# A change to a kernel

A Trainium2 kernel in raw Bass. Each change is traced through the code before it is run; then its result is given, and at the end why.

## The inputs

The reference program's inputs, by name, type and shape:

~~~text
L0_attn_x: float32 [4, 1024, 1024]
L0_attn_Wq: float32 [1024, 1024]
L0_attn_Wk: float32 [256, 1024]
L0_attn_Wv: float32 [256, 1024]
L0_attn_Wo: float32 [1024, 1024]
L0_ffn_in_gamma: float32 [1024]
L0_ffn_in_beta: float32 [1024]
L0_ffn_agg_w: float32 [1024, 1024]
L0_ffn_agg_b: float32 [1024]
L0_ffn_pn_gamma: float32 [1024]
L0_ffn_pn_beta: float32 [1024]
L0_ffn_d1_w: float32 [1024, 4096]
L0_ffn_d1_b: float32 [4096]
L0_ffn_d2_w: float32 [4096, 1024]
L0_ffn_d2_b: float32 [1024]
L0_ffn_bc_w: float32 [1024, 1024]
L0_ffn_bc_b: float32 [1024]
L0_ffn_gate_w: float32 [1024, 1024]
L0_ffn_gate_b: float32 [1024]
L0_ffn_out_gamma: float32 [1024]
L0_ffn_out_beta: float32 [1024]
~~~

## The kernel

This version passes the check below. Parts that the changes do not touch are left out, as marked.

~~~python
from contextlib import ExitStack
import concourse.bass as bass
from concourse import mybir
F32 = mybir.dt.float32
F32R = mybir.dt.float32r
ACT = mybir.ActivationFunctionType
ALU = mybir.AluOpType
AX = mybir.AxisListType
P = 128
B, T, C = 4, 1024, 1024
HEADS, KV, HS = 16, 4, 64
WINDOW, SINK = 512, 4
HID = 4096
KB = C // P
TB = T // P
HB = HID // P
BANK = 512
WB = WINDOW // P
WIDE = (WB + 1) * P
NEG = -3.0e38
SCALE = HS ** -0.5
# ... lines 22 to 29 left out
COLS = 32
# ... lines 31 to 39 left out
class LayerNormStats:
    def __init__(self, stats_done, var_done, rstd_done, eps_added, wait_over):
        self.wait_over = wait_over
        self.stats_done, self.var_done = stats_done, var_done
        self.rstd_done, self.eps_added = rstd_done, eps_added
def ln_statistics(dve, ln, n, src, rows, st, mv):
    for half in range(2):
        last = dve.bn_stats(st[0:rows, half, :], src[:, half * BANK:(half + 1) * BANK])
    last.then_inc(ln.stats_done, 1)
    dve.wait_ge(ln.stats_done, n + 1)
    dve.sem_inc(ln.wait_over, 1)
    dve.bn_aggr(mv[0:rows, :], st[0:rows, :, :]).then_inc(ln.var_done, 1)
def ln_rstd(pool, ln, n, mv, rstd, rows, eps, minus_half):
    pool.wait_ge(ln.var_done, n + 1)
    pool.tensor_tensor(rstd[0:rows, 1:2], mv[0:rows, 1:2], eps[0:rows, :], ALU.add).then_inc(ln.eps_added, 1)
    pool.wait_ge(ln.eps_added, n + 1)
    pool.tensor_tensor(rstd[0:rows, 0:1], rstd[0:rows, 1:2], minus_half[0:rows, :],
                       ALU.pow).then_inc(ln.rstd_done, 1)
def ln_apply(dve, ln, n, dst, src, mv, rstd, rows):
    dve.wait_ge(ln.rstd_done, n + 1)
    return dve.tensor_scalar(dst, src, mv[0:rows, 0:1], rstd[0:rows, 0:1], ALU.subtract, ALU.mult)
# ... lines 61 to 91 left out
def attend(nc, shared, y_stored, WT, Y, BC, XS, x, gate_w, Wq, Wk, Wv, in_gamma, in_beta, agg_w, agg_b, pn_gamma, pn_beta, d1_w, d1_b, d2_w, d2_b,
           bc_w, bc_b):
    with ExitStack() as ctx:
        def sb(name, shape, dt=F32):
            return ctx.enter_context(nc.sbuf_tensor(name, shape, dt))
        def ps(name, cols):
            return ctx.enter_context(nc.psum_tensor(name, [P, cols], F32))
        def sem(name):
            return ctx.enter_context(nc.semaphore(name))
        WIDTH = WIDE + SINK
        SINKS = GROUP * SINK
        x_hi, x_lo, w, ident = shared
        k_hi = sb("k_hi", [P, K_TILES, TB, P + SINK], F32R)
        k_lo = sb("k_lo", [P, K_TILES, TB, P + SINK], F32R)
        v = sb("v", [P, 3, TB, 2, HS])
        q = sb("q", [P, GROUP, T], F32R)
        q_hi, q_lo = q[:, 0:GROUP // 2, :], q[:, GROUP // 2:GROUP, :]
        probs = sb("probs", [P, 2 * GROUP, WIDTH])
        xn = [sb(f"xn{t}", [P, C])[:, :] for t in range(2)]
        pt = sb("pt", [P, PT_SLOTS, GROUP, P])
        mask = sb("mask", [P, WIDTH])
        mask4 = sb("mask4", [P, WIDE])
        y = [sb(f"y{n}", [P, 2 * P]) for n in range(2)]
        neg_max, row_sum, inv_sum = (sb(n, [P, 2 * GROUP]) for n in ("neg_max", "row_sum", "inv_sum"))
        fold = sb("fold", [P, 2, B])
        st = [sb(f"st{s}", [P, 2, 6]) for s in range(2)]
        mv = [sb(f"mv{s}", [P, 2]) for s in range(2)]
        rstd = [sb(f"rstd{s}", [P, 2]) for s in range(2)]
        eps_x, eps_ffn, minus_half = sb("eps_x", [P, 1]), sb("eps_ffn", [P, 1]), sb("minus_half", [P, 1])
        fw = [sb(f"fw{s}", [P, 4 * BANK]) for s in range(2)]
        rows = sb("rows", [P, BANK])
        small_rows = sb("small_rows", [P, C + KV * HS])
        thought = small_rows[0:B, 0:C]
        t_rows = small_rows[COLS:COLS + B, 0:C]
        bias_rows = small_rows[64:64 + B, 0:C]
        pt_sink = [small_rows[96:96 + SINKS, BANK * n:BANK * n + BANK].rearrange("p (h q) -> p h q", h=GROUP)
                   for n in range(2)]
        v_sink = small_rows[96:96 + SINKS, C:C + KV * HS].rearrange("p (g d) -> p g d", d=HS)
        own_head = sb("own_head", [SINKS, GROUP])
        sink_cols = [sb(f"sink_cols{n}", [P, GROUP, SINK]) for n in range(2)]
        affine = sb("affine", [P, 4, KB])
        d1_bias_rows = sb("d1_bias_rows", [P, HB, B])
        h_pre = sb("h_pre", [P, HB, B])
        cols = sb("cols", [P, HB * B + COLS - B])
        cols_view = cols[:, 0:HB * B].rearrange("p (k b) -> p k b", b=B)
        probs_flat, pt_flat = probs[:, :, :].rearrange("p s n -> p (s n)"), pt[:, :, :, :].rearrange("p s h q -> p (s h q)")
        first_raw = [probs_flat[:, C * i:C * i + C] for i in range(5)]
        first_x = xn + [pt_flat[:, C * i:C * i + C] for i in range(3)]
        vec_rows = y[0][0:4 * KB + HB, 0:P]
# ... lines 141 to 143 left out
        f_ps = o_ps
        f_cols = f_ps[:, 0:KB * B]
        small_loaded, bias_loaded, last_loaded = sem("small_loaded"), sem("bias_loaded"), sem("last_loaded")
        x_loaded = [sem(f"x_loaded{s}") for s in range(2)]
        first_x_loaded = [sem(f"first_x{s}") for s in range(5)]
        first_raw_loaded = [sem(f"first_raw{s}") for s in range(5)]
        raw_loaded = [sem(f"raw_loaded{s}") for s in range(2)]
        w_loaded = [sem(f"w_loaded{s}") for s in range(2)]
        kw_loaded = sem("kw_loaded")
        w_stored = [sem(f"w_stored{s}") for s in range(3)]
        vec_turned, vec_ready = sem("vec_turned"), sem("vec_ready")
        fw_loaded = [sem(f"fw_loaded{s}") for s in range(2)]
        raw_gate_loaded = [sem(f"raw_gate{n}") for n in range(2)]
        gate_high, gate_split, ahead_loaded = sem("gate_high"), sem("gate_split"), sem("ahead_loaded")
        bc_stored, xs_stored = sem("bc_stored"), sem("xs_stored")
# ... lines 159 to 164 stand in the diff
        x_full, x_high, x_taken = sem("x_full"), sem("x_high"), sem("x_taken")
        scores_ready, masked, exp_done = sem("scores_ready"), sem("masked"), sem("exp_done")
        inv_ready, normed = sem("inv_ready"), sem("normed")
        turned, pt_ready, pv_done, y_ready = sem("turned"), sem("pt_ready"), sem("pv_done"), sem("y_ready")
        fw_used, rows_ready, f_turned = sem("fw_used"), sem("rows_ready"), sem("f_turned")
        summed = sem("summed")
        t_rows_ready, cols_ready = sem("t_rows_ready"), sem("cols_ready")
        hid_turned, hid_ready, gelu_done = sem("hid_turned"), sem("hid_ready"), sem("gelu_done")
        folded, biased, thought_ready = sem("folded"), sem("biased"), sem("thought_ready")
        last_normed, rows_zeroed = sem("last_normed"), sem("rows_zeroed")
        AGG_TILES = 4
        D1_TILES, D2_TILES = 16, 16
        STEP_TILES = D1_TILES + D2_TILES
        BC0 = AGG_TILES + B * STEP_TILES
        FW_ALL = BC0 + AGG_TILES
        d1_view = d1_w.rearrange("(k p) (c n) -> c k p n", p=P, c=2)
        pairs_of = [m.rearrange("(k two p) n -> k p two n", two=2, p=P) for m in (agg_w, d2_w, bc_w)]
        def fw_source(n):
            if n < AGG_TILES:
# ... lines 184 to 186 left out
            t = (n - AGG_TILES) % STEP_TILES
            if t < D1_TILES:
                return d1_view[t // KB, t % KB]
# ... lines 190 to 199 left out
        HIDDEN_AT = [{2 + KB: 0, 2 + D1_TILES: 1}] * (B - 1) + [{2 + KB: 0, D1_TILES - 1: 1}]
# ... lines 201 to 204 left out
        STEPS = 3 * KB
# ... lines 206 to 233 left out
        FIRST = (V0, V0 + 1, K0, 0, 1)
# ... lines 235 to 237 left out
        ORDER = [("w", t, half) for t in FIRST[0:2] for half in range(2)]
        for t in range(TB + 1):
# ... lines 240 to 243 left out
            if t == 1:
                ORDER += [("w", FIRST[2], half) for half in range(2)]
            if t == 5:
                ORDER.append(("k", 0, 0))
        ORDER += [("w", t, half) for t in FIRST[3:] for half in range(2)]
# ... lines 249 to 262 left out
        def weight_rows(t):
            if t < K0:
                return [Wq[bass.ts(head_of(t // 2, t % 2, half), HS), :] for half in range(2)]
            W, row = (Wk, t - K0) if t < V0 else (Wv, t - V0)
            return [W[bass.ts(2 * row + half, HS), :] for half in range(2)]
        def stores_before(t):
            return t // 2 + 1 if t < K0 else t - K0
        def turned_in(b, s):
            if b == 0 and s in LATER:
                return "w", LATER[s]
            if b + 1 < B and 0 <= s - TURN0 < TB:
                return "x", b + 1, s - TURN0
            return None
        def turned_no(item):
            return LATER_NO[item[1]] if item[0] == "w" else len(LATER) + TB * (item[1] - 1) + item[2]
        def x_in(b, t):
            return xn[t % 2] if b else first_x[t % 5]
        def x_bank(u, half):
            return t_ps[(turns_before(u - 1) + min(turns_of((u - 1) % TB), 2) + half) % 2][:, :]
        def x_half(b, n):
            return 2 * len(LATER) + 2 * TB * (b - 1) + n
# ... lines 284 to 292 stand in the diff
                def fw_load(n):
                    if n >= FW_ALL:
                        return
                    if n >= 2:
                        sp.wait_ge(fw_used, n - 1)
                    two = n < AGG_TILES or n >= BC0 or (n - AGG_TILES) % STEP_TILES >= D1_TILES
                    dst = fw[n % 2][:, :].rearrange("p (two n) -> p two n", two=2) if two else fw[n % 2][:, :]
                    sp.dma_start(dst, fw_source(n)).then_inc(fw_loaded[n % 2], 16)
                def v_weights(slot):
                    sp.wait_ge(w_stored[slot], 16 * (KV + 1))
                    sp.dma_start(w[:, slot, :].bitcast(F32), WT[V0 + slot, :, :]).then_inc(w_loaded[slot], 16)
                def q_weights(g, slot):
                    sp.dma_start(w[:, slot, :].bitcast(F32), WT[2 * g + slot, :, :]).then_inc(w_loaded[slot], 16)
                def k_weights(m):
                    sp.wait_ge(w_stored[2], 32)
                    sp.dma_start(w[:, 2, :].bitcast(F32), WT[K0 + m, :, :]).then_inc(kw_loaded, 16)
                def store_weights(t):
                    slot = weight_slot(t)
                    if t in FIRST:
# ... lines 312 to 347 left out
                for t in range(2):
                    sp.dma_start(x_in(0, t), x[0, bass.ts(t, P), :]).then_inc(first_x_loaded[t], 16)
                sp.wait_ge(rows_zeroed, 1)
                sp.dma_start(thought, x[:, T - 1, :]).then_inc(last_loaded, 16)
                sp.dma_start(bias_rows, agg_b.partition_broadcast(B)).then_inc(bias_loaded, 16)
                for n, vec in enumerate((in_gamma, in_beta, pn_gamma, pn_beta)):
                    sp.dma_start(vec_rows[KB * n:KB * n + KB, :], vec.rearrange("(k p) -> k p", p=P)).then_inc(small_loaded, 16)
                sp.dma_start(vec_rows[4 * KB:4 * KB + HB, :], d1_b.rearrange("(k p) -> k p", p=P)).then_inc(small_loaded, 16)
                wait_made("x", 0, 1)
                sp.dma_start(x_in(0, 5), x[0, bass.ts(5, P), :]).then_inc(first_x_loaded[0], 16)
# ... lines 358 to 360 left out
                sp.dma_start(x_in(0, 6), x[0, bass.ts(6, P), :]).then_inc(first_x_loaded[1], 16)
                for i in (3, 4):
                    for half, rows_of in enumerate(weight_rows(FIRST[i])):
                        sp.dma_start(first_raw[i][bass.ts(half, HS), :], rows_of).then_inc(first_raw_loaded[i], 16)
                for t in FIRST[0:3]:
                    store_weights(t)
                for n in range(2, AGG_TILES + 2):
# ... lines 368 to 380 left out
                for t in FIRST[3:]:
                    store_weights(t)
                n = AGG_TILES + 2
                for b in range(B):
                    for s in range(UNITS):
# ... lines 386 to 402 left out
                        if b == B - 1:
# ... lines 404 to 411 left out
                            for k in GATE_AT.get(s, ()):
                                if k + 2 < KB:
# ... lines 414 to 433 left out
                for half in range(2):
                    sp.dma_start(BC[:, half, :], t_rows).then_inc(bc_stored, 16)
# ... lines 436 to 438 left out
            def _(pool):
                pool.memset(ident[:, :], 0.0)
                pool.memset(eps_x[:, :], EPS_X)
                pool.memset(eps_ffn[:, :], EPS_FFN)
                pool.memset(minus_half[:, :], -0.5)
# ... lines 444 to 464 left out
                                       base=SINK - 1, pattern=[[SINK, GROUP]], channel_multiplier=-1
                                       ).then_inc(own_ready, 1)
                def load_x(b, t):
                    if b == 0:
                        if t >= 5:
                            pool.wait_ge(j_full, NUMBER["x", 0, 2 * (t - 5) + 1] + 1)
                        pool.dma_start(x_in(0, t), x[0, bass.ts(t, P), :]).then_inc(first_x_loaded[t % 5], 16)
                        return
                    if t >= 2:
                        pool.wait_ge(x_full, x_half(b, 2 * (t - 2) + 1) + 1)
                    elif b == 1:
                        pool.wait_ge(x_full, 2 * (len(LATER) - 2 + t) + 2)
                    else:
                        pool.wait_ge(x_full, x_half(b - 1, 2 * (TB - 2 + t) + 1) + 1)
                    pool.dma_start(x_in(b, t), x[b, bass.ts(t, P), :]).then_inc(x_loaded[t % 2], 16)
# ... lines 480 to 486 stand in the diff
                    pool.wait_ge(j_taken, NUMBER["k", b, 2 * m] + 1)
                    for k in (k_hi, k_lo):
                        for block_no in range(WB + 1, TB):
                            last = pool.tensor_copy(k[:, m, block_no, P:P + SINK], k[:, m, 0, 0:SINK])
                    last.then_inc(k_sink_ready, 1)
                def v_sinks(b):
                    pool.wait_ge(j_taken, NUMBER["v", b, 0] + 1)
                    if b:
                        pool.wait_ge(pv_done, UNITS * b)
                    for head in range(GROUP):
                        pool.dma_start(v_sink[SINK * head:SINK * head + SINK, :, :].rearrange("p (m g) d -> p m g d", g=2),
                                       v_parts(b, 0)[0:SINK]).then_inc(v_sink_ready, 16)
                def pack_sinks(u):
                    slots = slice(GROUP * (u % 2), GROUP * (u % 2) + GROUP)
                    pool.wait_ge(normed, GROUP * u + GROUP)
                    if u >= 2:
                        pool.wait_ge(turned, turns_before(u - 1))
                    pool.tensor_copy(sink_cols[u % 2][:, :, :], probs[:, slots, WIDE:WIDE + SINK]
# ... lines 505 to 516 stand in the diff
                for b in range(B):
                    for s in range(UNITS):
                        if s == 0 and b:
                            thought_rstd(b)
                        if s == 2:
                            v_sinks(b)
                        if s == 8:
                            k_sinks(b, 1)
                        if b + 1 < B:
                            if s == 27:
                                k_sinks(b + 1, 0)
                            if 0 <= s - TURN0 + 1 < TB:
                                x_rstd(b + 1, s - TURN0 + 1)
                            if 0 <= s - TURN0 + 2 < TB:
                                load_x(b + 1, s - TURN0 + 2)
                        if has_sink(unit_of(s)[1]):
                            pack_sinks(UNITS * b + s)
            @block.scalar
            def _(act):
                def copy_rows(tiles):
                    act.wait_ge(fw_used, tiles)
                    act.activation(rows[:, :], f_ps[:, :], ACT.Copy).then_inc(rows_ready, 1)
                def take_high(kind, b, n):
                    made = (kind, b, n)
                    bank = bank_of(made)
                    act.wait_ge(j_full, NUMBER[made] + 1)
                    if kind == "w":
                        if b < K0:
                            act.wait_ge(w_stored[weight_slot(b)], 16)
                        dst, src = w[:, weight_slot(b), bass.ts(n, BANK)], bank
                    elif kind == "x":
                        t, half = divmod(n, 2)
                        dst, src = x_hi[:, 4 * half:4 * half + 4, bass.ts(t, P)], bank.rearrange("p (k n) -> p k n", n=P)
                    elif kind == "v":
                        dst = v_parts(b, n)
                        src = bank[:, KV * HS:2 * KV * HS].rearrange("p (m g d) -> p m g d", m=2, g=2)
                    elif kind == "k":
                        m, ch = divmod(n, 2)
                        dst, src = k_hi[:, m, 4 * ch:4 * ch + 4, 0:P], bank.rearrange("p (k n) -> p k n", n=P)
                    else:
                        dst, src = q_hi[:, n % 2, bass.ts(n // 2 % 2, BANK)], bank
                    act.activation(dst, src, ACT.Copy).then_inc(j_hi, 1)
                def turned_high(u, item, half):
                    act.wait_ge(x_full, 2 * turned_no(item) + half + 1)
                    if item[0] == "w":
                        t = item[1]
                        act.wait_ge(w_stored[weight_slot(t)], 16 * stores_before(t))
                        dst, src = w[:, weight_slot(t), bass.ts(half, BANK)], x_bank(u, half)
                    else:
# ... lines 566 to 568 left out
                        dst = x_hi[:, 4 * half:4 * half + 4, bass.ts(t, P)]
                        src = x_bank(u, half).rearrange("p (k n) -> p k n", n=P)
                    act.activation(dst, src, ACT.Copy).then_inc(x_high, 1)
# ... lines 572 to 579 left out
                def exponentials(b, s, head):
# ... lines 581 to 585 left out
                    act.activation(probs[:, slot, 0:width], probs[:, slot, 0:width], ACT.Exp,
                                   bias=neg_max[:, slot:slot + 1], scale=-1.0,
                                   accum_out=row_sum[:, slot:slot + 1]).then_inc(exp_done, 1)
                def step(b, s):
# ... lines 590 to 592 left out
                    def take_place(i):
                        if found[i] and found[i][4] == STEPS:
                            take_high(*found[i][:3])
# ... lines 596 to 606 left out
                    take_place(1)
                    for i in range(4, n):
                        take_turned(u - 1, i)
                    exponentials(b, s, 3)
                    take_place(2)
                    take_place(3)
                    if b == B - 1:
                        for k in GATE_AT.get(s, ()):
                            act.wait_ge(j_full, NUMBER["q", B - 1, 4 * KV - 1] + 1)
                            act.wait_ge(xs_stored, 32 * TB * B)
                            act.wait_ge(raw_gate_loaded[k % 2], 16 * (k // 2) + 16)
                            act.activation(x_hi[:, k, :], xn[k % 2], ACT.Copy).then_inc(gate_high, 1)
                    if HIDDEN_AT[b].get(s) == 1:
                        act.wait_ge(hid_ready, 2 * b + 2)
                        act.activation(cols_view, h_pre[:, :, :], ACT.Gelu).then_inc(gelu_done, 1)
# ... lines 622 to 634 stand in the diff
                        take_high("w", FIRST[2], 0)
                        take_high("w", FIRST[2], 1)
                    if t == 5:
                        take_high("k", 0, 0)
                copy_rows(AGG_TILES)
                for t in FIRST[3:]:
                    take_high("w", t, 0)
                    take_high("w", t, 1)
                take_high("k", 0, 1)
                take_high("q", 0, 0)
                take_high("q", 0, 1)
                for b in range(B):
                    for s in range(UNITS):
                        step(b, s)
                for i in range(WB + 1):
                    take_turned(UNITS * B - 1, i)
            @block.tensor
            def _(pe):
                pe.wait_ge(ident_ready, 1)
                pe.wait_ge(fold_ready, 1)
                def turn_rows(n):
                    pe.wait_ge(t_rows_ready, n + 1)
                    if n > 1:
                        pe.wait_ge(y_ready, UNITS * (n - 1) if n <= B else UNITS * (B - 1) + TURN_AT - 1)
                    for k in range(KB):
# ... lines 660 to 662 left out
                def ffn_tile(n, first, start, stop):
                    pe.wait_ge(fw_loaded[n % 2], 16 * (n // 2) + 16)
                    for j in range(4):
                        last = pe.matmul(f_ps[COLS * j:COLS * j + COLS, :], cols[:, B * first[j]:B * first[j] + COLS],
                                         fw[n % 2][:, bass.ts(j, BANK)], start=start, stop=stop)
                    last.then_inc(fw_used, 1)
                def square_tile(n, k, tiles):
                    ffn_tile(n, (2 * k, 2 * k, 2 * k + 1, 2 * k + 1), k == 0, k == tiles - 1)
                def fold_rows(n):
# ... lines 672 to 676 left out
                    for ch in range(2):
                        last = pe.matmul(f_ps[COLS * ch:COLS * ch + B, :], fold[:, ch, :], rows[:, :], start=True, stop=True)
# ... lines 679 to 685 left out
                def turn(b, n):
                    t, half = divmod(n, 2)
                    wait_bank(("x", b, n))
                    pe.wait_ge(xn_ready, TB * b + t + 1)
                    for c in range(4):
                        last = pe.transpose(bank_of(("x", b, n))[:, bass.ts(c, P)], x_in(b, t)[:, bass.ts(4 * half + c, P)],
                                            ident[:, :])
                    last.then_inc(j_full, 1)
                def turn_weights(i):
                    t = FIRST[i]
# ... lines 696 to 702 left out
                def turn_vectors():
                    pe.wait_ge(small_loaded, 16 * 5)
                    pe.transpose(f_ps[:, 0:4 * KB + HB], vec_rows, ident[0:4 * KB + HB, 0:4 * KB + HB]
                                 ).then_inc(vec_turned, 1)
                def turn_later(u, item):
# ... lines 708 to 711 left out
                    else:
                        _, b, t = item
                        src = x_in(b, t)
                        pe.wait_ge(xn_ready, TB * b + t + 1)
# ... lines 716 to 728 left out
                def v_proj(b, t):
# ... lines 730 to 737 left out
                    for c in range(KB):
                        for xs, parts in ((x_hi, 2), (x_lo, 1)):
                            last = pe.matmul(bank_of(("v", b, t))[:, 0:parts * KV * HS], xs[:, c, bass.ts(t, P)],
                                             both[:, 0:parts, :, bass.ts(c, P)],
                                             start=(c == 0 and xs is x_hi), stop=(c == KB - 1 and xs is x_lo))
                    last.then_inc(j_full, 1)
                def proj(kind, b, n, a, z):
                    slot, ch = (n % 2, n // 2 % 2) if kind == "q" else (2, n % 2)
                    if a == 0:
# ... lines 747 to 749 left out
                        if b == 0 and t in FIRST:
# ... lines 751 to 857 left out
                def turn_hidden(b, s, half):
# ... lines 859 to 861 left out
                    for i in range(4):
                        last = pe.matmul(f_ps[:, 4 * B * i:4 * B * i + 4 * B], rows[:, bass.ts(i, P)], spread,
                                         start=True, stop=True)
                    last.then_inc(hid_turned, 1)
                def ffn_step(b, s):
# ... lines 867 to 870 left out
                    for t in TILES_AT[b][s]:
                        n = AGG_TILES + STEP_TILES * b + t
                        first, last = t == TILES_AT[b][s][0], t == TILES_AT[b][s][-1]
                        if t < D1_TILES:
                            if t == 0:
                                pe.wait_ge(cols_ready, 2 + b)
                            k = t % KB
# ... lines 878 to 911 left out
                        turn_hidden(b, s, HIDDEN_AT[b][s])
                    ffn_step(b, s)
                    scores(b, s, 1)
                    turn_two(2)
                    fill(1)
                    turn_two(4)
                    fill(2)
                    if u:
                        values(u - 1)
                    fill(3)
                turn_weights(0)
                turn_weights(1)
                for t in range(TB + 1):
                    if t < TB:
                        turn(0, 2 * t)
# ... lines 927 to 943 stand in the diff
                        fold_rows(0)
                turn_weights(3)
                turn_weights(4)
                proj("k", 0, 1, 0, STEPS)
                turn_rows(1)
                proj("q", 0, 0, 0, STEPS)
                proj("q", 0, 1, 0, STEPS)
                for b in range(B):
                    for s in range(UNITS):
                        step(b, s)
                for i in range(WB + 2):
                    turn_probs(UNITS * B - 1, i)
                values(UNITS * B - 1)
            @block.vector
            def _(dve):
# ... lines 959 to 964 left out
                def scale_cols(gamma, n):
                    dve.wait_ge(f_turned, n + 1)
                    for k in range(KB):
                        last = dve.tensor_scalar(cols_view[:, k, :], f_cols[:, B * k:B * k + B],
                                                 affine[:, gamma, k:k + 1], affine[:, gamma + 1, k:k + 1],
                                                 ALU.mult, ALU.add)
                    last.then_inc(cols_ready, 1)
                def add_rows(n, dst, carry):
                    dve.wait_ge(folded, n + 1)
                    for ch in range(2):
                        part = bass.ts(ch, BANK)
                        out = dst[:, part] if carry is None else rows[COLS * ch:COLS * ch + B, :]
                        last = dve.tensor_tensor(out, f_ps[COLS * ch:COLS * ch + B, :], bias_rows[:, part], ALU.add)
                        if carry is None:
                            last.then_inc(thought_ready, 1)
                    if carry is not None:
                        last.then_inc(biased, 1)
                        dve.wait_ge(biased, n)
                        for ch in range(2):
                            part = bass.ts(ch, BANK)
                            dve.tensor_tensor(dst[:, part], carry[:, part], rows[COLS * ch:COLS * ch + B, :],
                                              ALU.add).then_inc(thought_ready, 1)
                def stats(b, t):
                    if b:
# ... lines 989 to 994 stand in the diff
                             ).then_inc(xn_ready, 1)
                def take_low(kind, b, n):
                    made = (kind, b, n)
                    bank = bank_of(made)
                    dve.wait_ge(j_hi, NUMBER[made] + 1)
                    if kind == "v":
                        dst = v_parts(b, n)
                        dve.tensor_tensor(dst, bank[:, 0:KV * HS].rearrange("p (m g d) -> p m g d", m=2, g=2), dst,
                                          ALU.add).then_inc(j_taken, 1)
                        return
                    if kind == "w":
                        if b < K0:
                            dve.wait_ge(w_stored[weight_slot(b)], 16)
                        dst, hi = w[:, weight_slot(b), C + BANK * n:C + BANK * n + BANK], w[:, weight_slot(b), bass.ts(n, BANK)]
                        src = bank
                    elif kind == "x":
                        t, half = divmod(n, 2)
                        at = (slice(None), slice(4 * half, 4 * half + 4), bass.ts(t, P))
                        dst, hi, src = x_lo[at], x_hi[at], bank.rearrange("p (k n) -> p k n", n=P)
                    elif kind == "k":
                        m, ch = divmod(n, 2)
                        at = (slice(None), m, slice(4 * ch, 4 * ch + 4), slice(0, P))
                        dst, hi, src = k_lo[at], k_hi[at], bank.rearrange("p (k n) -> p k n", n=P)
                    else:
                        at = (slice(None), n % 2, bass.ts(n // 2 % 2, BANK))
                        dst, hi, src = q_lo[at], q_hi[at], bank
                    dve.tensor_tensor(dst, src, hi.bitcast(F32), ALU.subtract).then_inc(j_taken, 1)
                def turned_low(u, item, half):
                    dve.wait_ge(x_high, 2 * turned_no(item) + half + 1)
                    if item[0] == "w":
                        t = item[1]
                        dve.wait_ge(w_stored[weight_slot(t)], 16 * stores_before(t))
                        dst = w[:, weight_slot(t), C + BANK * half:C + BANK * half + BANK]
                        src, hi = x_bank(u, half), w[:, weight_slot(t), bass.ts(half, BANK)]
                    else:
# ... lines 1030 to 1033 left out
                        dst, src, hi = x_lo[at], x_bank(u, half).rearrange("p (k n) -> p k n", n=P), x_hi[at]
                    dve.tensor_tensor(dst, src, hi.bitcast(F32), ALU.subtract).then_inc(x_taken, 1)
                def mask_scores(b, s, head):
# ... lines 1037 to 1045 left out
                    dve.tensor_tensor_reduce(out=probs[:, slot, 0:width], in0=s_ps[head % 2][:, 0:width], in1=m,
                                             scale=-SCALE, scalar=-NEG, op0=ALU.add, op1=ALU.min,
# ... lines 1048 to 1053 left out
                def divide(b, s, head):
# ... lines 1055 to 1060 left out
                    dve.tensor_scalar(probs[:, slot, 0:width], probs[:, slot, 0:width], inv_sum[:, slot:slot + 1], None,
                                      ALU.mult).then_inc(normed, 1)
# ... lines 1063 to 1067 left out
                def take_sinks(u):
# ... lines 1069 to 1074 left out
                    dve.tensor_tensor(pt_sink[u % 2],
                                      t_ps[n % 2][0:SINKS, 0:P].unsqueeze(1).to_broadcast([SINKS, GROUP, P]),
                                      own_head[:, :].unsqueeze(2).to_broadcast([SINKS, GROUP, P]),
                                      ALU.mult).then_inc(sinks_out, 1)
                def add_hidden(b, half):
                    n = 16 * half
                    dve.wait_ge(hid_turned, 2 * b + half + 1)
                    if b == 0 and half == 0:
                        dve.wait_ge(vec_ready, 1)
                    dve.tensor_tensor(h_pre[:, n:n + 16, :].rearrange("p (j i) r -> p j i r", i=4),
                                      f_ps[:, 0:16 * B].rearrange("p (i j r) -> p j i r", j=4, r=B),
                                      d1_bias_rows[:, n:n + 16, :].rearrange("p (j i) r -> p j i r", i=4),
                                      ALU.add).then_inc(hid_ready, 1)
                def add_sums(b, s):
                    n, group = TILES_AT[b][s][-1], (0, KB, D1_TILES, STEP_TILES)
                    dve.wait_ge(fw_used, AGG_TILES + STEP_TILES * b + n + 1)
                    if sums_before(b, s):
                        dve.wait_ge(summed, sums_before(b, s))
                    if TILES_AT[b][s][0] in group:
                        if TILES_AT[b][s][0] in (0, STEP_TILES):
                            dve.wait_ge(folded, 1 + b + (TILES_AT[b][s][0] == STEP_TILES))
                        last = dve.tensor_copy(rows[:, :], f_ps[:, :])
                    else:
                        last = dve.tensor_tensor(rows[:, :], f_ps[:, :], rows[:, :], ALU.add)
                    last.then_inc(summed, 1)
                    if n in (KB - 1, D1_TILES - 1, STEP_TILES - 1, STEP_TILES + AGG_TILES - 1):
                        dve.wait_ge(summed, sums_before(b, s) + 1)
                        dve.sem_inc(rows_ready, 1)
                def think(b):
                    n = Q_LNS + LNS * b + TB
                    dve.wait_ge(thought_ready, 2 + 2 * b)
                    ln_statistics(dve, ln, n, thought, B, st[0], mv[0])
                def apply_thought(b):
                    ln_apply(dve, ln, Q_LNS + LNS * b + TB, t_rows, thought, mv[0], rstd[0], B
                             ).then_inc(t_rows_ready, 1)
                def step(b, s):
# ... lines 1111 to 1120 left out
                    if b and s == 0:
                        if b == 1:
                            dve.wait_ge(bias_loaded, 32)
                        add_rows(b, thought, thought)
# ... lines 1125 to 1131 left out
                    if b == B - 1 and s == FOLD_AT:
                        add_rows(B, thought, thought)
                        dve.wait_ge(thought_ready, 2 + 2 * B)
                        dve.tensor_copy(t_rows, thought).then_inc(t_rows_ready, 1)
                    if b == B - 1 and s == TURN_AT:
                        dve.wait_ge(f_turned, 2 + B)
                        dve.tensor_copy(cols_view[:, 0:KB, :], f_cols.rearrange("p (k b) -> p k b", b=B)
                                        ).then_inc(cols_ready, 1)
                    if b == B - 1 and s == BC_FOLD_AT:
                        dve.wait_ge(bias_loaded, 48)
                        add_rows(1 + B, t_rows, None)
# ... lines 1143 to 1153 left out
                    take_place(1)
                    if u and has_sink((u - 1) % TB):
                        take_sinks(u - 1)
                    invert(b, s, 1)
                    divide(b, s, 2)
                    divide(b, s, 3)
                    if ahead is not None:
                        normalise(b + 1, ahead)
                    if b and s == 0:
                        apply_thought(b)
                    take_place(2)
                    take_place(3)
                    if b == B - 1:
                        for k in GATE_AT.get(s, ()):
                            dve.wait_ge(gate_high, k + 1)
# ... lines 1169 to 1174 stand in the diff
                dve.wait_ge(filled, 1)
                stats(0, 0)
# ... lines 1177 to 1206 stand in the diff
                        take_low("v", 0, t - 2)
# ... lines 1208 to 1214 stand in the diff
                        take_low("k", 0, 0)
                take_low("v", 0, TB - 1)
                dve.wait_ge(bias_loaded, 16)
                add_rows(0, thought, None)
                think(0)
                for t in FIRST[3:]:
                    take_low("w", t, 0)
                    take_low("w", t, 1)
                apply_thought(0)
                take_low("k", 0, 1)
                scale_cols(2, 1)
                take_low("q", 0, 0)
                take_low("q", 0, 1)
                for b in range(B):
                    for s in range(UNITS):
# ... lines 1230 to 1233 left out
def finish(nc, shared, y_stored, Wo, Y, BC, XS, x, gate_b, out_gamma, out_beta, out):
    TILES = B * TB
    with ExitStack() as ctx:
        def sb(name, shape, dt=F32):
            return ctx.enter_context(nc.sbuf_tensor(name, shape, dt))
        def ps(name):
            return ctx.enter_context(nc.psum_tensor(name, [P, C], F32))
        def sem(name):
            return ctx.enter_context(nc.semaphore(name))
        wo = sb("wo", [P, O_TILES, 2, KB, P], F32R)
        g_hi, g_lo, operands, ident = shared
        gate_bias, gamma, beta, bc = (sb(n, [P, C]) for n in ("gate_bias", "gamma", "beta", "bc"))
        xt = [sb(f"b_x{s}", [P, C]) for s in range(2)]
        xn = [sb(f"b_xn{s}", [P, C]) for s in range(2)]
        yt = [sb(f"b_y{s}", [P, C]) for s in range(2)]
# ... lines 1249 to 1251 left out
        a, res = sb("b_a", [P, C]), sb("b_res", [P, C])
        eps_x, eps_ffn, minus_half = sb("b_eps_x", [P, 1]), sb("b_eps_ffn", [P, 1]), sb("b_minus_half", [P, 1])
        st = [sb(f"b_st{s}", [P, 2, 6]) for s in range(2)]
        mv = [sb(f"b_mv{s}", [P, 2]) for s in range(2)]
        rstd = [sb(f"b_rstd{s}", [P, 2]) for s in range(2)]
# ... lines 1257 to 1269 left out
        ln = LayerNormStats(sem("b_ln_stats"), sem("b_ln_var"), sem("b_ln_rstd"), sem("b_ln_eps"), sem("b_ln_wait_over"))
        xn_ready = sem("b_xn_ready")
# ... lines 1272 to 1300 left out
        with nc.Block() as block:
            @block.sync
            def _(sp):
# ... lines 1304 to 1320 left out
                for dst, vec in ((gamma, out_gamma), (beta, out_beta)):
                    sp.dma_start(dst[:, :], vec.partition_broadcast(P)).then_inc(vec_loaded, 16)
# ... lines 1323 to 1342 left out
            def _(pool):
                pool.memset(eps_x[:, :], EPS_X)
                pool.memset(eps_ffn[:, :], EPS_FFN)
                pool.memset(minus_half[:, :], -0.5).then_inc(filled, 1)
                pool.wait_ge(filled, 1)
                ln_rstd(pool, ln, 0, mv[0], rstd[0], P, eps_x, minus_half)
                def body(t, s, pair, group):
                    if follows(t, 1):
                        ln_rstd(pool, ln, post_no(t) - 1, mv[1 - s], rstd[1 - s], P, eps_x, minus_half)
                    ln_rstd(pool, ln, post_no(t), mv[s], rstd[s], P, eps_ffn, minus_half)
                tiles(pool, body)
            @block.scalar
            def _(act):
# ... lines 1356 to 1358 left out
                def hi_part(dst, src, ready):
                    act.activation(dst[:, :, :].rearrange("p k n -> p (k n)"), src[:, :], ACT.Copy).then_inc(ready, 1)
# ... lines 1361 to 1374 left out
            def _(pe):
                def products(out_, hi, lo, w_hi, w_lo, blocks=range(KB)):
                    for c in blocks:
                        for lhs, rhs in ((hi, w_hi), (hi, w_lo), (lo, w_hi)):
                            for half in range(2):
                                last = pe.matmul(out_[:, bass.ts(half, BANK)], lhs[:, c, :], rhs(c, half),
                                                 start=(c == 0 and lhs is hi and rhs is w_hi),
                                                 stop=(c == KB - 1 and lhs is lo))
# ... lines 1383 to 1388 left out
                def gate(t, s, blocks=range(KB)):
                    return products(gate_ps[s], x_hi[s], x_lo[s], parts[0], parts[1], blocks)
                for n in range(O_TILES):
# ... lines 1392 to 1398 left out
                    for c in range(KB):
# ... lines 1400 to 1412 left out
            def _(dve):
                start_counted(dve, res_ready, gated, y_lo_ready, mixed, z_ready)
                def apply_input(n, s):
                    ln_apply(dve, ln, n, xn[s][:, :], xt[s][:, :], mv[s], rstd[s], P).then_inc(xn_ready, 1)
                dve.wait_ge(x_loaded[0], 16)
                ln_statistics(dve, ln, 0, xt[0], P, st[0], mv[0])
# ... lines 1419 to 1423 left out
                def lo_part(dst, src, hi, hi_ready, n, ready):
                    dve.wait_ge(hi_ready, n)
                    dve.tensor_tensor(dst[:, :, :].rearrange("p k n -> p (k n)"), src[:, :],
# ... lines 1427 to 1430 left out
                def body(t, s, pair, group):
# ... lines 1432 to 1435 left out
                    if follows(t, 1):
                        dve.wait_ge(x_loaded[1 - s], 16 * (pair + (s == 1)) + 16)
                        ln_statistics(dve, ln, n - 1, xt[1 - s], P, st[1 - s], mv[1 - s])
# ... lines 1439 to 1441 left out
                    dve.tensor_tensor(a[:, :], a[:, :], bc[:, :], ALU.mult).then_inc(mixed, 1)
# ... lines 1443 to 1447 left out
                    ln_statistics(dve, ln, n, a, P, st[s], mv[s])
                    ln_apply(dve, ln, n, a[:, :], a[:, :], mv[s], rstd[s], P).then_inc(normed, 1)
                    dve.wait_ge(normed, t + 1)
                    dve.tensor_tensor(a[:, :], a[:, :], gamma[:, :], ALU.mult).then_inc(scaled, 1)
# ... lines 1452 to 1454 left out
                    dve.tensor_tensor(a[:, :], a[:, :], res[:, :], ALU.mult).then_inc(silu_done, 1)
                    dve.wait_ge(silu_done, t + 1)
                    dve.wait_ge(out_done, t + 1)
                    dve.tensor_tensor(a[:, :], out_ps[:, :], a[:, :], ALU.mult).then_inc(gated, 1)
# ... lines 1459 to 1463 left out
def program(nc, x, Wq, Wk, Wv, Wo, in_gamma, in_beta, agg_w, agg_b, pn_gamma, pn_beta, d1_w, d1_b, d2_w, d2_b,
            bc_w, bc_b, gate_w, gate_b, out_gamma, out_beta, out):
    WT = nc.dram_tensor("WT", (O0, P, 2 * C), F32, kind="Internal").ap()
    Y = nc.dram_tensor("Y", (B * TB, P, KB, P), F32, kind="Internal").ap()
    BC = nc.dram_tensor("BC", (B, 2, C), F32, kind="Internal").ap()
    XS = nc.dram_tensor("XS", (B * TB, 2, P, KB * P), F32, kind="Internal").ap()
    with ExitStack() as ctx:
        shared = [ctx.enter_context(nc.sbuf_tensor(name, shape, F32R))
                  for name, shape in (("x_hi", [P, KB, T]), ("x_lo", [P, KB, T]), ("w", [P, 3, 2 * C]))]
# ... lines 1473 to 1500 left out
~~~

## The check

Each version is built for the chip and then run in the instruction-level simulator with its race detector on. The run must end, and the outputs must be finite and agree with the reference within bounds. A version can fail by a data race, a semaphore race, a deadlock, NaN or inf, wrong values, a read of memory that it has not written, or a refusal by the build. The simulator fills memory that was never written with NaN and refuses most reads of bytes that still belong to an earlier tile.

## Change 1, to the kernel above

~~~diff
--- before.py
+++ after.py
@@ -159,6 +159,7 @@
         filled, masks_ready, ident_ready, fold_ready = (sem("filled"), sem("masks_ready"), sem("ident_ready"),
                                                         sem("fold_ready"))
         ln = LayerNormStats(sem("ln_stats"), sem("ln_var"), sem("ln_rstd"), sem("ln_eps"), sem("ln_wait_over"))
+        shift_ready = sem("shift_ready")
         xn_ready, k_sink_ready, v_sink_ready = sem("xn_ready"), sem("k_sink_r"), sem("v_sink_r")
         own_ready, sinks_packed, sinks_out = sem("own_ready"), sem("sinks_packed"), sem("sinks_out")
         j_full, j_hi, j_taken = sem("j_full"), sem("j_hi"), sem("j_taken")
@@ -284,9 +285,9 @@
         def v_parts(b, t):
             return v[:, 0:2 + b % 2:1 + b % 2, t, :, :]
         Q_LNS, LNS = 2, TB + 1
-        FIRST_LNS = (2, 4)
+        FIRST_LNS = (4, 6)
         def x_ln(b, t):
-            return t + (t >= 2) + (t >= 3) if b == 0 else Q_LNS + LNS * b + t
+            return t + (t >= 4) + (t >= 5) if b == 0 else Q_LNS + LNS * b + t
         with nc.Block() as block:
             @block.sync
             def _(sp):
@@ -480,7 +481,13 @@
                 for t in range(2, 5):
                     load_x(0, t)
                 def x_rstd(b, t):
+                    if b == 0 and t >= 2:
+                        pool.wait_ge(xn_ready, t - 1)
                     ln_rstd(pool, ln, x_ln(b, t), mv[t % 2], rstd[t % 2], P, eps_x, minus_half)
+                    if b == 0:
+                        pool.wait_ge(ln.rstd_done, x_ln(b, t) + 1)
+                        pool.tensor_scalar(rstd[t % 2][:, 1:2], mv[t % 2][:, 0:1], rstd[t % 2][:, 0:1], -1.0,
+                                           ALU.mult, ALU.mult).then_inc(shift_ready, 1)
                 def thought_rstd(b):
                     ln_rstd(pool, ln, Q_LNS + LNS * b + TB, mv[0], rstd[0], B, eps_ffn, minus_half)
                 def k_sinks(b, m):
@@ -505,12 +512,13 @@
                                      ).then_inc(sinks_packed, 1)
                 for t in range(TB):
                     x_rstd(0, t)
-                    if t == 1:
-                        ln_rstd(pool, ln, FIRST_LNS[0], mv[0], rstd[0], B, eps_x, minus_half)
-                    if t == 2:
-                        ln_rstd(pool, ln, FIRST_LNS[1], mv[1], rstd[1], B, eps_ffn, minus_half)
                     if t == 3:
                         load_x(0, 7)
+                        pool.wait_ge(xn_ready, 3)
+                        ln_rstd(pool, ln, FIRST_LNS[0], mv[0], rstd[0], B, eps_x, minus_half)
+                    if t == 4:
+                        pool.wait_ge(xn_ready, 4)
+                        ln_rstd(pool, ln, FIRST_LNS[1], mv[1], rstd[1], B, eps_ffn, minus_half)
                 build_masks()
                 thought_rstd(0)
                 k_sinks(0, 0)
@@ -622,13 +630,20 @@
                 for i in range(3):
                     act.dma_start(first_raw[i], (Wv[0:P, :], Wv[P:2 * P, :], Wk[0:P, :])[i]
                                   ).then_inc(first_raw_loaded[i], 16)
-                for t in FIRST[0:2]:
-                    take_high("w", t, 0)
-                    take_high("w", t, 1)
+                def normalise(t):
+                    act.wait_ge(shift_ready, t + 1)
+                    act.activation(x_in(0, t), x_in(0, t), ACT.Identity, scale=rstd[t % 2][:, 0:1],
+                                   bias=rstd[t % 2][:, 1:2]).then_inc(xn_ready, 1)
+                for t in range(2):
+                    take_high("w", FIRST[t], 0)
+                    take_high("w", FIRST[t], 1)
+                    normalise(t)
                 for t in range(TB + 1):
                     if t < TB:
                         take_high("x", 0, 2 * t)
                         take_high("x", 0, 2 * t + 1)
+                    if 1 <= t < TB - 1:
+                        normalise(t + 1)
                     if t >= 1:
                         take_high("v", 0, t - 1)
                     if t == 1:
@@ -927,17 +942,17 @@
                         turn(0, 2 * t + 1)
                     if t == 1:
                         turn_vectors()
-                    if t == 3:
+                    if t == 5:
                         pe.wait_ge(vec_ready, 1)
                         turn_rows(0)
                     if t >= 1:
                         v_proj(0, t - 1)
                     if t == 1:
                         turn_weights(2)
-                    if 4 <= t < 4 + AGG_TILES:
-                        if t == 4:
+                    for n in {6: (0,), 7: (1,), 8: (2, 3)}.get(t, ()):
+                        if n == 0:
                             pe.wait_ge(cols_ready, 1)
-                        square_tile(t - 4, t - 4, AGG_TILES)
+                        square_tile(n, n, AGG_TILES)
                     if t == 5:
                         proj("k", 0, 0, 0, STEPS)
                     if t == TB:
@@ -989,6 +1004,8 @@
                         dve.wait_ge(x_loaded[t % 2], 16 * (4 * (b - 1) + t // 2) + 16)
                     else:
                         dve.wait_ge(first_x_loaded[t % 5], 16 * (t // 5) + 16)
+                        if t >= 2:
+                            dve.wait_ge(shift_ready, t - 1)
                     ln_statistics(dve, ln, x_ln(b, t), x_in(b, t), P, st[t % 2], mv[t % 2])
                 def normalise(b, t):
                     ln_apply(dve, ln, x_ln(b, t), x_in(b, t), x_in(b, t), mv[t % 2], rstd[t % 2], P
@@ -1169,6 +1186,7 @@
                             dve.tensor_tensor(x_lo[:, k, :], xn[k % 2], x_hi[:, k, :].bitcast(F32),
                                               ALU.subtract).then_inc(gate_split, 1)
                 def first_thought(n):
+                    dve.wait_ge(shift_ready, 3 + n)
                     ln_statistics(dve, ln, FIRST_LNS[n], thought, B, st[n], mv[n])
                 def apply_first(n, dst, done):
                     ln_apply(dve, ln, FIRST_LNS[n], dst, thought, mv[n], rstd[n], B).then_inc(done, 1)
@@ -1177,30 +1195,13 @@
                 take_low("w", FIRST[0], 0)
                 take_low("w", FIRST[0], 1)
                 for t in range(TB + 1):
-                    if t < TB:
-                        normalise(0, t)
                     if t == 0:
                         stats(0, 1)
                         take_low("w", FIRST[1], 0)
                         take_low("w", FIRST[1], 1)
-                    if t == 1:
-                        dve.wait_ge(last_loaded, 16)
-                        first_thought(0)
-                    if t == 2:
-                        dve.wait_ge(last_normed, 1)
-                        first_thought(1)
                     if t >= 1:
                         take_low("x", 0, 2 * t - 2)
                         take_low("x", 0, 2 * t - 1)
-                    if t == 1:
-                        apply_first(0, thought, last_normed)
-                        dve.wait_ge(vec_turned, 1)
-                        dve.tensor_copy(affine[:, :, :].rearrange("p n k -> p (n k)"), f_ps[:, 0:4 * KB])
-                        for row in range(B):
-                            last = dve.tensor_copy(d1_bias_rows[:, :, row], f_ps[:, 4 * KB:4 * KB + HB])
-                        last.then_inc(vec_ready, 1)
-                    if t == 2:
-                        apply_first(1, t_rows, t_rows_ready)
                     if 1 <= t < TB - 1:
                         stats(0, t + 1)
                     if t >= 2:
@@ -1208,7 +1209,21 @@
                     if t == 2:
                         take_low("w", FIRST[2], 0)
                         take_low("w", FIRST[2], 1)
+                    if t == 2:
+                        dve.wait_ge(last_loaded, 16)
+                        first_thought(0)
                     if t == 3:
+                        apply_first(0, thought, last_normed)
+                        dve.wait_ge(last_normed, 1)
+                        first_thought(1)
+                    if t == 4:
+                        apply_first(1, t_rows, t_rows_ready)
+                        dve.wait_ge(vec_turned, 1)
+                        dve.tensor_copy(affine[:, :, :].rearrange("p n k -> p (n k)"), f_ps[:, 0:4 * KB])
+                        for row in range(B):
+                            last = dve.tensor_copy(d1_bias_rows[:, :, row], f_ps[:, 4 * KB:4 * KB + HB])
+                        last.then_inc(vec_ready, 1)
+                    if t == 5:
                         dve.wait_ge(vec_ready, 1)
                         scale_cols(0, 0)
                     if t == 6:
~~~

### Trace

1. Hunks in order.
- New semaphore `shift_ready`.
- `FIRST_LNS` becomes (4, 6), and `x_ln(0, t)` becomes `t + (t >= 4) + (t >= 5)`.
- Pool `x_rstd`: for b = 0 a wait on `xn_ready` (t >= 2) and a third op that writes `rstd[t % 2][:, 1:2]` from `mv[t % 2]` and increments `shift_ready`.
- Pool first loop: thought rstds move to t = 3 and t = 4, each behind an `xn_ready` wait.
- ACT: `normalise(t)` with ACT.Identity on `x_in(0, t)`, incrementing `xn_ready`.
- PE: `turn_rows(0)` moves from t = 3 to t = 5, and the aggregation tiles move to t = 6, 7, 8.
- DVE `stats`: a `shift_ready` wait for b = 0, t >= 2.
- DVE `first_thought`: a wait `shift_ready >= 3 + n`.
- DVE first loop: `normalise(0, t)` is removed; the two thought norms and the `affine` copies move to t = 2, 3, 4; `scale_cols` moves to t = 5.

2. Numbering. `x_ln(0, t)` for t = 0..7 gives 0, 1, 2, 3, 5, 7, 8, 9, and the thoughts take 4 and 6. `think(0)` uses 2 + 8 = 10. DVE order is stats 0, 1, 2, 3 (loop t = 2), thought 4 (end of t = 2), stats(0,4) = 5 (t = 3), thought 6 (t = 3), stats(0,5) = 7 (t = 4), then 8 and 9. Pool order is 0, 1, 2, 3, then 4 at t = 3, 5 and 6 at t = 4, then 7, 8, 9. Both agree, so the counted waits in `ln_rstd` name the right LayerNorm.

3. Does the start hang? DVE runs stats(0,0), and Pool makes `shift_ready` 1. ACT does two `take_high` calls on FIRST[0], then normalises tile 0. DVE takes the low parts of FIRST[0], runs stats(0,1), and ACT can normalise tile 1. At DVE t = 1, `take_low("x", 0, 0)` and 1 need tile 0 turned. stats(0,2) waits `shift_ready >= 1`, and Pool's x_rstd(0,2) waits `xn_ready >= 1`. ACT's normalise(2) follows its x takes at t = 1, and PE turns tile 2 afterwards. No cycle appears here.

4. Middle of the loop, for a hang. first_thought(0) waits `shift_ready >= 3`, which x_rstd(0,2) gives. Pool's LN 4 waits `xn_ready >= 3`, given by ACT at t = 1. LN 6 waits `xn_ready >= 4`, given at ACT t = 2. DVE reaches `vec_ready` at t = 4 from PE work at t <= 3, and PE asks for it at t = 5. `scale_cols` at DVE t = 5 needs `turn_rows(0)` at PE t = 5, and PE asks for `cols_ready` at t = 6. These waits all point backwards. `ffn_tile` still runs for n = 0, 1, 2, 3, in order.

5. New operands. `pool.tensor_scalar(rstd..., mv..., rstd..., -1.0, mult, mult)` touches SBUF only and gives -mean * rstd. ACT computes func(scale * in + bias), so scale = rstd and bias = -mean * rstd is the intended norm; the Trainium skill's ScalarE page lets scale and bias be per-partition operands. The Pool op waits on `rstd_done` before reading column 0. Column 1 held var + eps, whose read has completed by that same wait.

6. Reuse of `rstd[t % 2]` by x tiles. Pool's x_rstd(0,2) waits `xn_ready >= 1`, so ACT has finished tile 0 with rstd[0]. Pool's LN 4 writes rstd[0] after `xn_ready >= 3`, so tile 2 is finished. LN 6 writes rstd[1] after `xn_ready >= 4`, so tile 3 is finished.

7. Reuse of `mv[0]` by the first thought. DVE's bn_aggr for LN 4 waits `shift_ready >= 3`, so Pool has read tile 2's mean and variance. That write is ordered. The next writer of mv[0] is stats(0,4), since 4 % 2 = 0. Where does it stand relative to the readers of LN 4's result?

8. In the new DVE loop, the line `if 1 <= t < TB - 1: stats(0, t + 1)` stands before the `if t == 3:` block. The queue is therefore:
- t = 2: `first_thought(0)`, where bn_aggr writes mv[0][0:4].
- t = 3: `take_low("x", 0, 4)` and 5, then `stats(0, 4)`, where bn_aggr writes mv[0][0:128], then `take_low("v", 0, 1)`.
- t = 3, later: `apply_first(0, thought, last_normed)`, which reads mv[0][0:4, 0:1] and rstd[0].

The old code ran apply_first(0) at t = 1 ahead of stats(0,2), so mv[0] was still the thought's.

9. Is Pool's read for LN 4, `pool.tensor_tensor(rstd[0:rows, 1:2], mv[0:rows, 1:2], eps...)`, ordered before stats(0,4) writes mv[0]? Its waits are `var_done >= 5` and `xn_ready >= 3`. Before the new bn_aggr, DVE waits `j_hi` for x parts 4 and 5, `first_x_loaded[4] >= 16`, `shift_ready >= 3` and its own `stats_done >= 6`. `shift_ready` of 3 comes from x_rstd(0,2), before LN 4 on Pool. The `j_hi` chain runs through ACT's take_high at t = 2, PE's turn of tile 2 and `xn_ready` 3, which again rests on `shift_ready` 3. Nothing in it needs LN 4 on Pool. A Pool read and a DVE write of mv[0][0:4, 1] are thus unordered.

10. The rstd side has the same hole. Pool's x_rstd(0,4) waits `xn_ready >= 3`, already met, and `var_done >= 6`, then writes rstd[0]. DVE's apply_first(0) reads rstd[0][0:4, 0] after `rstd_done >= 5`. Pool waits on no `last_normed` or other mark of that read, so write and read are unordered.

11. The second thought repeats it. first_thought(1) writes mv[1] at t = 3. stats(0,5) at t = 4 waits `shift_ready >= 4`, given by tile 3 before LN 6, and overwrites mv[1] before apply_first(1). Pool's x_rstd(0,5) waits `xn_ready >= 4` and overwrites rstd[1] beside apply_first(1)'s read.

12. Values as well: even with Pool's read early, DVE program order puts tile 4's mean in mv[0] before apply_first(0) subtracts it. The thought would be centred on another row's mean. That would show only at the output comparison, after the unordered accesses have been met.

13. Remaining places. `vec_turned` writes f_ps at PE t = 1 and DVE copies it at t = 4, while PE's next f_ps write, at t = 5, waits `vec_ready`, so that bank is guarded. `affine` is first read by scale_cols after `vec_ready`. ACT's in-place write of x_in(0, t) comes after `shift_ready >= t + 1`, hence after the bn_stats reads. The bank order inside `wait_bank` is left out.

14. Weighing: the numbering and progress of the waits hold. The faults are the mv[0]/mv[1] overwrites and the rstd[0]/rstd[1] overwrites between a thought's statistics and its apply. The earliest is stats(0,4)'s bn_aggr on mv[0] against Pool's LN 4 read, with no ordering chain on any schedule. The race detector should report it ahead of the wrong values that also follow. The forecast is a data race.

Verdict before the run: it fails with a data race (chance of passing: 3 in 100).

### Result

The version failed with a data race.

~~~text
RaceCondition: Single-core race (core 0)
WRITE(st0) without proper synchronization with prior op READ(st0) which is DVE instruction #29, but this WRITE is only synchronized with DVE instructions through #28.
Prior Instruction I-16096 : DVE BNStatsAggregate out=[dt.float32@mv0_set:[[2, 4], [1, 2]]] in=[dt.float32@st0_set:[[12, 4], [1, 12]]]  update:S[ln_var]++1
Current Instruction I-16103 : DVE BNStats wait:S[shift_ready]>=3 out=[dt.float32@st0_set:[[12, 128], [1, 6]]] in=[dt.float32@pt_set+2048:[[3072, 128], [1, 512]]] 
~~~

## Trying a fix

The message names `st0`, where steps 7 to 11 name `mv` and `rstd`. The reader is DVE #29, `bn_aggr` of `first_thought(0)` on 4 partitions. The writer is the 128-partition `bn_stats` of `stats(0, 4)`, whose input `pt_set+2048` is `first_x[4]`. Its wait `shift_ready >= 3` is met by tile 2, LN 2, so it says nothing of LN 4. The change put `apply_first(0, ...)` after `stats(0, 4)`. `stats(0, 5)` overtakes LN 6 on `st[1]` likewise. Each apply must come before the next statistics of its slot: its `rstd_done` wait covers `bn_aggr` and Pool's read, and a wait on its own mark covers its reads of `mv` and `rstd`. `first_thought(1)` stays after `stats(0, 4)`, so the numbers 5 and 6 hold. A later `shift_ready` count alone would leave the mean overwritten.

~~~diff
--- before.py
+++ after.py
@@ -1203,4 +1203,10 @@
                         take_low("x", 0, 2 * t - 2)
                         take_low("x", 0, 2 * t - 1)
+                    if t == 3:
+                        apply_first(0, thought, last_normed)
+                        dve.wait_ge(last_normed, 1)
+                    if t == 4:
+                        apply_first(1, t_rows, t_rows_ready)
+                        dve.wait_ge(t_rows_ready, 1)
                     if 1 <= t < TB - 1:
                         stats(0, t + 1)
@@ -1214,9 +1220,6 @@
                         first_thought(0)
                     if t == 3:
-                        apply_first(0, thought, last_normed)
-                        dve.wait_ge(last_normed, 1)
                         first_thought(1)
                     if t == 4:
-                        apply_first(1, t_rows, t_rows_ready)
                         dve.wait_ge(vec_turned, 1)
                         dve.tensor_copy(affine[:, :, :].rearrange("p n k -> p (n k)"), f_ps[:, 0:4 * KB])
~~~

`stats(0, 4)` now follows `rstd_done >= 5` and `last_normed >= 1`; `stats(0, 5)` follows `rstd_done >= 7` and `t_rows_ready >= 1`. Pool's next `rstd` writes follow through `var_done`. The new waits need Pool's LN 4 and LN 6, whose `xn_ready` counts 3 and 4 come from earlier ACT work, and `load_x(0, 7)` needs only tile 2 turned, so no cycle shows. The remaining risk is a second fault in left-out lines, such as bank waits or weight loads around the moved aggregation tiles. Chance of passing: 77 in 100.

The patched version passed the check.

The run confirms that the named race is gone and that none of the kinds of failure tested for remains; the patched version was not run on a chip. The patch cures the fault. It gives up an overlap: `stats(0, 4)` and `stats(0, 5)` now wait for Pool's LN 4 and LN 6. Neither moved apply was tested alone. A later `shift_ready` count in `stats(0, 4)` would not cure the race either: count 4 comes before LN 4 on Pool and leaves the race and the overwritten mean, and count 5 comes from tile 4 itself, so the wait would hang.

## Why change 1 failed

The rule behind the message is that on DVE even a same-engine overwrite needs a wait that covers the earlier read, or an explicit drain between the two.

In the passing kernel `apply_first(0)` ran before the next `stats` on its set, and its `rstd_done` wait covered `bn_aggr` through Pool.

The pair on `st0` is a write after a read on one engine, and the run does not show whether a chip would be harmed by that pair alone. A chip would likely be harmed anyway (not run): by code order `mv0` holds tile 4's mean when `apply_first(0)` reads it.

The trace in hindsight. Steps 7 to 9 decided it: a tile's statistics come between a thought's statistics and its apply, on one shared set, behind a wait that stops at tile 2. The named pair differs, though. Step 14, "The earliest is stats(0,4)'s bn_aggr on mv[0] against Pool's LN 4 read", is false: the `bn_stats` of the same call writes `st0` earlier, against LN 4's `bn_aggr`. Steps 7 to 12 never tested `st`. The `mv` and `rstd` overwrites of steps 9 to 12 follow from the code but are not in the message; the patched version orders them too, by putting each apply and a wait on its mark before the next statistics. Its pass shows no fault from the left-out `wait_bank` lines of step 13, but does not show what they hold.

To carry over. When an apply is moved behind a later statistics call on the same buffer set, recount what that call's wait proves for every buffer of the set (`st`, `mv`, `rstd`), the first one written included, since the removed order carried the `rstd_done` wait.
